# A change to a kernel

A Trainium2 kernel in raw Bass. Each change is traced through the code before it is run; then its result is given, and at the end why.

## The inputs

From the reference program:

~~~python
kernel_name = 'mk_decoder_postln_d2_seqx_r2_49fa31'
~~~

The reference program's inputs, by name, type and shape:

~~~text
x: float32 [2, 2048, 512]
ctx_1024: float32 [2, 77, 512]
L0_attn_A: float32 [512, 16, 16]
L0_attn_Bp: float32 [512, 16]
L0_attn_Cp: float32 [512, 16]
L0_attn_Dp: float32 [512]
L0_attn_Wg: float32 [512, 512]
L0_attn_bg: float32 [512]
L0_attn_gamma: float32 [512]
L0_attn_beta: float32 [512]
L0_xattn_Wk: float32 [512, 512]
L0_xattn_Wv: float32 [512, 512]
L0_xattn_bv: float32 [512]
L0_xattn_Wq: float32 [512, 512]
L0_xattn_bq: float32 [512]
L0_xattn_Wo: float32 [512, 512]
L0_xattn_bo: float32 [512]
L0_ffn_w_gate: float32 [1536, 512]
L0_ffn_w_up: float32 [1536, 512]
L0_ffn_w_down: float32 [512, 1536]
L1_attn_in_proj_w: float32 [2048, 512]
L1_attn_conv_w: float32 [1024, 1, 4]
L1_attn_conv_b: float32 [1024]
L1_attn_x_proj_w: float32 [33, 1024]
L1_attn_dt_proj_w: float32 [1024, 1]
L1_attn_dt_proj_b: float32 [1024]
L1_attn_A_log: float32 [16]
L1_attn_D: float32 [1024]
L1_attn_out_proj_w: float32 [512, 1024]
L1_attn_ln_g: float32 [1024]
L1_attn_ln_b: float32 [1024]
L1_xattn_Wq: float32 [512, 512]
L1_xattn_bq: float32 [512]
L1_xattn_Wk: float32 [512, 512]
L1_xattn_bk: float32 [512]
L1_xattn_Wv: float32 [512, 512]
L1_xattn_bv: float32 [512]
L1_xattn_Wo: float32 [512, 512]
L1_xattn_bo: float32 [512]
L1_ffn_rhs: float32 [512, 512]
~~~

## The kernel

This version passes the check below. Parts that the changes do not touch are left out, as marked.

~~~python
from contextlib import ExitStack
import numpy as np
import concourse.bass as bass
from concourse import mybir
ALU = mybir.AluOpType
ACT = mybir.ActivationFunctionType
AX = mybir.AxisListType
F32 = mybir.dt.float32
BF16 = mybir.dt.bfloat16
B, L, D = 2, 2048, 512
T = B * L
P = 128
# ... lines 13 to 20 left out
GB = 4
# ... lines 22 to 28 left out
        for sem in self.sems:
# ... lines 30 to 35 left out
    def sb(self, name, shape, dt=F32):
        return self.ctx.enter_context(self.nc.sbuf_tensor(f"{self.stage}_{name}", shape, dt))
    def ps(self, name, shape, dt=F32):
        return self.ctx.enter_context(self.nc.psum_tensor(f"{self.stage}_{name}", shape, dt))
    def sem(self, name, free=0):
        self.sems.append(self.nc.alloc_semaphore(name=f"{self.stage}_{name}"))
        if free:
            self.free[self.sems[-1].name] = free
        return self.sems[-1]
def gate_stage(nc, x_t, wg_t, bg, xgp):
    NT = 512
    with ExitStack() as ctx:
        s = Scope(nc, ctx, "gate")
        w = s.sb("w", [P, KD, D])
        bias = s.sb("bias", [P, KD])
# ... lines 51 to 60 left out
        def _(sp):
            sp.dma_start(w[:], wg_t.rearrange("(k p) e -> p k e", p=P)).then_inc(w_in, 16)
            sp.dma_start(bias[:], bg).then_inc(w_in, 16)
# ... lines 64 to 84 left out
        def _(act):
            act.wait_ge(w_in, 33)
            with act.Fori(0, T // NT // 2) as i:
                for u in range(2):
                    act.wait_ge(prod, 1 + i * (2 * KD))
                    for e in range(KD):
                        act.wait_ge(mm, 1 + i * (2 * KD) + (u * KD + e + 1))
                        nc.scalar.activation(g[:, u, e], ps[:, u, e], ACT.Sigmoid,
                                             bias=bias[:, e:e + 1]).then_inc(gated, 1)
# ... lines 94 to 109 left out
def powers_stage(nc, a_pk, b_pk, c_pk, dp_pk, e0, mask, ident, keep, hp_d):
    HB = G // GB
    NS = 4
    with ExitStack() as ctx:
# ... lines 114 to 218 left out
        def _(dve):
            dve.wait_ge(cst, 1 + 16 * 7)
            with dve.Fori(0, HB // NS) as i:
# ... lines 222 to 237 left out
                for u in range(NS):
                    dve.wait_ge(h_mm[u], 1 + i + 1)
                    hb = bass.ds((i * NS + u) * GB, GB)
                    nc.vector.scalar_tensor_tensor(out=h[:, hb], in0=ps1[:, u, :, 64], scalar=e0s[:, 0:1], in1=dp[:, hb],
                                                   op0=ALU.add, op1=ALU.add).then_inc(h_ok[u], 1)
def ssm_stage(nc, xgp, keep, hp_d, mask, ident, ygp):
    HB = G // GB
    with ExitStack() as ctx:
# ... lines 246 to 249 left out
        bd = s.sb("bd", [P, 2, 2, GB, P])
# ... lines 251 to 298 left out
        def _(pool):
            pool.wait_ge(cst, 33)
            with pool.Fori(0, HB // 2) as i:
                for u in range(2):
                    pool.wait_ge(kmm[u], 1 + i * LV)
                    expand(nc.gpsimd, bd[:, u, 1], keep["bk"][:, bass.ds((i * 2 + u) * GB, GB)], msk[:]).then_inc(bdr[u], 1)
                    expand(nc.gpsimd, bd[:, u, 0], keep["pw"][:, 0, bass.ds((i * 2 + u) * GB, GB)], msk[:]).then_inc(bdr[u], 1)
                for l in range(1, LV):
                    for u in range(2):
# ... lines 308 to 311 left out
                        expand(nc.gpsimd, bd[:, u, l % 2], keep["pw"][:, l, bass.ds((i * 2 + u) * GB, GB)], msk[:]).then_inc(bdr[u], 1)
        @block.vector
        def _(dve):
            dve.wait_ge(cst, 33)
            dve.wait_ge(toep, 1 + 16 * TAU)
            with dve.Fori(0, HB // 2) as i:
# ... lines 318 to 321 left out
                for l in range(LV):
                    for u in range(2):
# ... lines 324 to 331 left out
                        nc.vector.tensor_tensor(sv, sv, kv, ALU.add).then_inc(kad[u], 1)
        @block.tensor
        def _(pe):
            pe.wait_ge(cst, 33)
            with pe.Fori(0, HB // 2) as i:
                for u in range(2):
                    pe.wait_ge(bdr[u], 1 + i * (LV + 1) + 1)
                    pe.wait_ge(yev[u], 1 + i)
                    for g in range(GB):
                        last = nc.tensor.transpose(psa[:, u, g, 0:P], bd[:, u, 1, g], idn[:])
# ... lines 342 to 348 left out
                for l in range(LV):
                    for u in range(2):
# ... lines 351 to 355 left out
                        for g in range(GB):
                            sv = S[:, u, g].rearrange("p (b j) -> p b j", b=B)
                            kv = psb[:, u, g].rearrange("p (b j) -> p b j", b=B)
                            last = nc.tensor.matmul(kv[:, :, sh:], bd[:, u, l % 2, g], sv[:, :, 0:NJ - sh], start=True, stop=True)
# ... lines 360 to 369 left out
def context_stage(nc, ctx_t, w, rows, keep, ident):
    with ExitStack() as ctx:
# ... lines 372 to 425 left out
        def _(act):
# ... lines 427 to 429 left out
            for e in range(KD):
                last = nc.scalar.activation(vp[:, e], ps[:, 4 + e, 0:NC], ACT.Identity, bias=bv0[:, e:e + 1])
            last.then_inc(ev, 1)
            act.wait_ge(mm, 4)
            for e in range(KD):
                last = nc.scalar.activation(keep["k1"][:, e], ps[:, e, 0:NC], ACT.Identity, bias=bk1[:, e:e + 1])
# ... lines 436 to 445 left out
class Norms:
# ... lines 447 to 462 left out
    def take_root(self, nc, act, i, eps):
        act.wait_ge(self.aggr, 1 + i * NU + NU)
        nc.scalar.activation(self.sd[:], self.mv[:, :, 1], ACT.Sqrt, bias=eps).then_inc(self.root, 1)
    def apply(self, nc, out, src, u):
        return nc.vector.tensor_scalar(out, src, self.mv[:, u, 0:1], self.rs[:, u:u + 1], ALU.subtract, ALU.mult)
def attn0_stage(nc, ygp, x_d, gamma, beta, bo, ident, keep, x2_d, amax_d):
    SC = float(D) ** -0.5
    with ExitStack() as ctx:
# ... lines 471 to 490 left out
        names = ["cst", "set", "yin0", "yin1", "xin0", "xin1", "ytr", "aok", "agm", "abt", "sum", "x1ok", "xtr", "xte", "sc", "mxo", "nmo",
                 "ex", "rpo", "prn", "ptr", "pte", "vo", "res", "x2ok", "amo", "st", "out", "seen"]
# ... lines 493 to 498 left out
        NB = T // P // NU
# ... lines 500 to 510 left out
        def blocks(eng, front, pair, back):
# ... lines 512 to 516 left out
            back(NB - 1, 1)
# ... lines 518 to 550 left out
        def _(pool):
# ... lines 552 to 555 left out
            with pool.Fori(0, NB) as i:
                for u in range(NU):
# ... lines 558 to 560 left out
                    nc.gpsimd.tensor_tensor(a[:, u], a[:, u], bt[:], ALU.add).then_inc(q["abt"], 1)
        @block.tensor
        def _(pe):
# ... lines 564 to 581 left out
            def scores(m):
                pe.wait_ge(q["ex"], 1 + m * NU)
# ... lines 584 to 608 left out
            def back(m, v):
# ... lines 610 to 612 left out
            blocks(pe, front, pair, back)
        @block.scalar
        def _(act):
# ... lines 616 to 620 left out
            def exps(m):
                act.wait_ge(q["nmo"], 1 + m + 1)
                for u in range(NU):
                    nc.scalar.activation(pr[:, u], sps[:, u * LC:(u + 1) * LC], ACT.Exp, bias=nm[:, u:u + 1], scale=SC, accum_out=sm[:, u:u + 1]).then_inc(q["ex"], 1)
# ... lines 625 to 632 left out
            def pair(n, m, v, more):
                na.take_root(nc, act, n, eps[:])
                copy_x1(m)
                exps(m)
# ... lines 637 to 639 left out
            def back(m, v):
                copy_x1(m)
                exps(m)
                copy_probs(m)
                nd.take_root(nc, act, m, eps[:])
            blocks(act, front, pair, back)
        @block.vector
        def _(dve):
# ... lines 648 to 656 left out
            def add_x(n, v):
                for u in range(NU):
                    dve.wait_ge(q["abt"], 1 + n * NU + u + 1)
                    dve.wait_ge(q[f"xin{v}"], 1 + (n - v) * (NU * 8) + NU * 16)
                    nc.vector.tensor_tensor(a[:, u], a[:, u], x[:, v, u], ALU.add).then_inc(q["sum"], 1)
# ... lines 662 to 673 left out
            def normalise(m):
                dve.wait_ge(q["ex"], 1 + m * NU + NU)
# ... lines 676 to 679 left out
            def add_attention(m, v):
                for u in range(NU):
                    dve.wait_ge(q["vo"], 1 + m * NU + u + 1)
                    nc.vector.tensor_tensor(r2[:, u], big[:, u % 2], x1[:, v, u], ALU.add).then_inc(q["res"], 1)
# ... lines 684 to 707 left out
            def back(m, v):
# ... lines 709 to 712 left out
            blocks(dve, front, pair, back)
# ... lines 714 to 717 left out
TB = 512
def weights_stage(nc, w_up, w_gate, w_down, ident, upT, gateT, downT):
    with ExitStack() as ctx:
        s = Scope(nc, ctx, "wq")
        idn = s.sb("idn", [P, P])
        NB = 2
# ... lines 724 to 742 left out
        def _(dve):
            for n in range(len(tiles)):
# ... lines 745 to 755 left out
                nc.vector.tensor_scalar(w[:, b], w[:, b], MAGIC, MAGIC, ALU.add, ALU.subtract).then_inc(t2, 1)
# ... lines 757 to 770 left out
        def _(act):
            for n, (_, dst, j) in enumerate(tiles):
                for q in range(3):
# ... lines 774 to 776 left out
                    if n < 8:
                        o = dst[:, :, (3 * j + q) * P:(3 * j + q + 1) * P]
                    else:
                        o = dst[:, 4 * q:4 * q + 4, j * P:(j + 1) * P]
# ... lines 781 to 806 left out
def up_gate_stage(nc, scx, x2_d, amx_d, ident, upT, gateT, up_d, gate_d, amu_d, amg_d):
    with ExitStack() as ctx:
# ... lines 809 to 822 left out
        NB = T // TB
# ... lines 824 to 826 left out
        def _(sp):
            xs.load(sp, amx_d)
            sp.dma_start(idn[:], ident).then_inc(cst, 16)
            with sp.Fori(0, NB // 2) as i:
# ... lines 831 to 833 left out
                for v in range(2):
                    for m in range(M):
                        n = v * M + m
                        dst = (up_d, gate_d)[m % 2].rearrange("(h p) t -> h p t", p=P)[m // 2]
                        sp.wait_ge(ev, 1 + i * (2 * M) + n + 1)
                        sp.wait_ge(mxd, 1 + i * (2 * M) + n + 1)
                        sp.dma_start(dst[:, bass.ds((i * 2 + v) * TB, TB)], o[:, n % NO]).then_inc(st[n % NO], 16)
# ... lines 841 to 849 left out
        def _(dve):
            xs.dve_part(nc, dve)
            dve.wait_ge(xs.ok, 2)
            with dve.Fori(0, NB // 2) as i:
                dve.wait_ge(xin, 1 + i * 32 + 32)
                for v in range(2):
                    nc.vector.tensor_scalar(x[:, v], x[:, v], xs.mul, MAGIC, ALU.mult, ALU.add).then_inc(qa, 1)
                    dve.wait_ge(qa, 1 + i * 2 + v + 1)
                    nc.vector.tensor_scalar(x[:, v], x[:, v], MAGIC, None, ALU.subtract).then_inc(qb, 1)
# ... lines 859 to 890 left out
        def _(act):
            act.wait_ge(xs.ok, 2)
            with act.Fori(0, NB // 2) as i:
# ... lines 894 to 898 left out
                for v in range(2):
                    for m in range(M):
# ... lines 901 to 903 left out
                        nc.scalar.activation(o[:, n % NO], ps[:, n % 6], ACT.Copy, scale=xs.s).then_inc(ev, 1)
CW_ = 2048
NT_ = HB_ * T // CW_
def gate_chain_stage(nc, scx, gate_d, amg_d, g2_d, am2_d):
    NB = 4
    with ExitStack() as ctx:
# ... lines 910 to 937 left out
        def _(pool):
            nc.gpsimd.memset(magic[:], -MAGIC).then_inc(mset, 1)
            gs.pool_part(nc, pool)
            with pool.Fori(0, NI) as i:
                for u in range(NB):
                    pool.wait_ge(sg, 1 + i * NB + u + 1)
                    pool.sem_inc(seen)
                    nc.gpsimd.tensor_scalar(z[:, u], z[:, u], 65536.0, MAGIC, ALU.mult, ALU.add).then_inc(b1, 1)
        @block.scalar
        def _(act):
            act.wait_ge(mset, 2)
            with act.Fori(0, NI) as i:
                for u in range(NB):
                    act.wait_ge(a1, 1 + i * NB + u + 1)
                    nc.scalar.activation(g[:, u], g[:, u], ACT.Identity, bias=magic[:]).then_inc(a2, 1)
                    act.wait_ge(a2, 1 + i * NB + u + 1)
                    act.wait_ge(st[u], 1 + i * 16)
                    nc.scalar.activation(z[:, u], g[:, u], ACT.Sigmoid, scale=gs.s).then_inc(sg, 1)
# ... lines 956 to 961 left out
        def _(dve):
            gs.dve_part(nc, dve)
            dve.wait_ge(gs.ok, 2)
            def round_gate(i, u):
                dve.wait_ge(gin[u], 1 + i * 16 + 16)
                nc.vector.tensor_scalar(g[:, u], g[:, u], gs.mul, MAGIC, ALU.mult, ALU.add).then_inc(a1, 1)
            def multiply(i, u):
                dve.wait_ge(b1, 1 + i * NB + u + 1)
                nc.vector.tensor_scalar(z[:, u], z[:, u], MAGIC, 65535.0, ALU.subtract, ALU.min).then_inc(b2, 1)
# ... lines 971 to 981 left out
def product_stage(nc, scx, g2_d, up_d, am2_d, amu_d, o_d, amo_d):
    NB = 4
    with ExitStack() as ctx:
# ... lines 985 to 1016 left out
        def _(pool):
# ... lines 1018 to 1021 left out
            with pool.Fori(0, NI) as i:
                for u in range(NB):
                    pool.wait_ge(zin[u], 1 + i * 16 + 16)
                    pool.sem_inc(seen)
                    nc.gpsimd.tensor_scalar(z[:, u], z[:, u], us.mul, MAGIC, ALU.mult, ALU.add).then_inc(b1, 1)
        @block.scalar
        def _(act):
            act.wait_ge(mset, 2)
            def unmagic(i, u):
                act.wait_ge(a1, 1 + i * NB + u + 1)
                nc.scalar.activation(g[:, u], g[:, u], ACT.Identity, bias=magic[:]).then_inc(a2, 1)
# ... lines 1033 to 1045 left out
        def _(dve):
# ... lines 1047 to 1051 left out
            def round_gate(i, u):
                dve.wait_ge(gin[u], 1 + i * 16 + 16)
                nc.vector.tensor_scalar(g[:, u], g[:, u], s2.mul, MAGIC, ALU.mult, ALU.add).then_inc(a1, 1)
            def multiply(i, u):
                dve.wait_ge(a2, 1 + i * NB + u + 1)
                dve.wait_ge(b1, 1 + i * NB + u + 1)
                nc.vector.scalar_tensor_tensor(out=z[:, u], in0=z[:, u], scalar=MAGIC, in1=g[:, u], op0=ALU.subtract, op1=ALU.mult).then_inc(pr, 1)
# ... lines 1059 to 1067 left out
def down_stage(nc, scx, o_d, amo_d, downT, x2_d, x3_d):
    with ExitStack() as ctx:
# ... lines 1070 to 1103 left out
        def _(dve):
# ... lines 1105 to 1108 left out
            def round_o(n, v):
                dve.wait_ge(oin, 1 + n * 16 + 16)
                nc.vector.tensor_scalar(o[:, v], o[:, v], os_.mul, MAGIC, ALU.mult, ALU.add).then_inc(a1, 1)
                dve.wait_ge(a1, 1 + n + 1)
                nc.vector.tensor_scalar(o[:, v], o[:, v], MAGIC, None, ALU.subtract).then_inc(a2, 1)
            def finish(n, v):
                dve.wait_ge(xin, 1 + n * 16 + 16)
                for u in range(NU):
                    dve.wait_ge(mm, 1 + 2 * NU + n * NU + u + 1)
                    nc.vector.scalar_tensor_tensor(out=x[:, u], in0=ps[:, v, u], scalar=os_.s, in1=x[:, u], op0=ALU.mult, op1=ALU.add).then_inc(res, 1)
# ... lines 1119 to 1150 left out
                act.dma_start(yr[bass.ds(i, 1)].rearrange("n p a d -> (n p) a d"), y[:]).then_inc(st, 16)
            act.wait_ge(st, 1 + NI * 16)
def dram(nc, name, shape, dt=F32):
    return nc.dram_tensor(name, shape, dt, kind="Internal").ap()
def ffn_layer(nc, w_up, w_gate, w_down, ident, x2_d, amx_d, x3_d):
    with ExitStack() as ctx:
        s = Scope(nc, ctx, "ffn")
        scx = s.sb("scx", [P, 10])
        upT, gateT, downT = s.sb("upT", [P, KD, HID]), s.sb("gateT", [P, KD, HID]), s.sb("downT", [P, HB_, D])
        up_d, gate_d, g2_d, o_d = [dram(nc, f"ffn_{n}", [HID, T]) for n in ("up_d", "gate_d", "g2_d", "o_d")]
        amu, amg = [dram(nc, f"ffn_{n}", [P, T // TB, HB_]) for n in ("amu", "amg")]
        am2, amo = [dram(nc, f"ffn_{n}", [P, NT_]) for n in ("am2", "amo")]
        weights_stage(nc, w_up, w_gate, w_down, ident, upT, gateT, downT)
        up_gate_stage(nc, scx, x2_d, amx_d, ident, upT, gateT, up_d, gate_d, amu, amg)
        amu, amg = [a.rearrange("p n h -> p (n h)") for a in (amu, amg)]
        gate_chain_stage(nc, scx, gate_d, amg, g2_d, am2)
        product_stage(nc, scx, g2_d, up_d, am2, amu, o_d, amo)
        down_stage(nc, scx, o_d, amo, downT, x2_d, x3_d)
DI = 1024
CB = DI // P
NS = 16
NX = 2 * NS + 1
def inner_stage(nc, x3_d, ident, win_t, conv_w, conv_b, xp_t, dtw, dtb, a_log, sel_b, keepA, viol, u_d, dt_d, w_d, xd_d, xt_d):
    NB = T // TB
    with ExitStack() as ctx:
        s = Scope(nc, ctx, "in")
        idn = s.sb("idn", [P, P])
        win = s.sb("win", [P, KD, DI])
        cw, cb = s.sb("cw", [P, CB, 4]), s.sb("cb", [P, CB])
        xp = s.sb("xp", [P, CB, NX])
        wd, bd = s.sb("wd", [P, CB]), s.sb("bd", [P, CB])
        isb = s.sb("isb", [NX, P])
        one = s.sb("one", [1, P])
        al = s.sb("al", [P, NS])
        x = s.sb("x", [P, 4, D])
        xt = s.sb("xt", [P, KD, TB])
# ... lines 1187 to 1193 stand in the diff
        q3, r3 = s.sb("q3", [P, 3]), s.sb("r3", [P, 3])
        um, vb, eb, hb_ = s.sb("um", [P, CB]), s.sb("vb", [P, 2, CB]), s.sb("eb", [P, CB]), s.sb("hb", [P, 2, CB])
        slow, fast = s.sb("slow", [P, 1]), s.sb("fast", [P, 1])
        ps = s.ps("ps", [P, 2, TB])
        ac = s.ps("ac", [P, 2, TB])
# ... lines 1199 to 1205 stand in the diff
        dst, wst = [[s.sem(f"{n}{c}") for c in range(CB)] for n in ("dst", "wst")]
        s.start()
        block = ctx.enter_context(nc.Block())
        xr = x3_d.rearrange("(n a p) d -> n p a d", a=4, p=P)
        xt_v = xt_d.rearrange("(k p) t -> p k t", p=P)
        u_v = u_d.rearrange("(c p) t -> p c t", p=P)
        RG = KD + CB
        LB = 3
        @block.sync
        def _(sp):
            sp.dma_start(idn[:], ident).then_inc(idl, 16)
            sp.dma_start(x[:], xr[0]).then_inc(xin, 16)
# ... lines 1218 to 1245 stand in the diff
                sp.wait_ge(t, 1 + NB // 2 * 16)
            for c in range(CB):
                sp.wait_ge(dst[c], 1 + NB * 16)
                sp.wait_ge(wst[c], 1 + NB * 16)
        @block.tensor
        def _(pe):
            pe.wait_ge(idl, 17)
            pe.wait_ge(ones, 2)
            def transposes(n):
                pe.wait_ge(xin, 1 + n * 16 + 16)
                for k in range(KD):
                    r = n * RG + k
                    pe.wait_ge(rev, 1 + max(r - 1, 0))
                    for a in range(4):
                        last = nc.tensor.transpose(ps[:, r % 2, a * P:(a + 1) * P], x[:, a, k * P:(k + 1) * P], idn[:])
                    last.then_inc(rmm, 1)
                pe.wait_ge(rev, 1 + n * RG + KD)
            def project(n, c):
                r = n * RG + KD + c
                pe.wait_ge(rev, 1 + r - 1)
                for k in range(KD):
                    last = nc.tensor.matmul(ps[:, r % 2], win[:, k, c * P:(c + 1) * P], xt[:, k], start=(k == 0), stop=(k == KD - 1))
                last.then_inc(rmm, 1)
            def x_proj(m):
                pe.wait_ge(uok, 1 + m * CB + CB)
                pe.wait_ge(rl, 1 + m * CB)
                pe.wait_ge(ab, 1 + m * CB)
                for c in range(CB):
                    last = nc.tensor.matmul(px[0:NX], xp[:, c], u[:, m % 2, c], start=(c == 0), stop=(c == CB - 1))
                last.then_inc(xdm, 1)
            def spread_dt(m):
                pe.wait_ge(xde, 1 + m + 1)
                nc.tensor.matmul(px[:], one[:], xd[0:1], start=True, stop=True).then_inc(pdm, 1)
            for n in range(NB + 1):
                m = n - 1
                if n < NB:
                    transposes(n)
                    if n == 0:
                        pe.wait_ge(cst, 1 + 8 * 16)
                    project(n, 0)
                if m >= 0:
                    x_proj(m)
                if n < NB:
                    project(n, 1)
                if m >= 0:
                    spread_dt(m)
                if n < NB:
                    for c in range(2, CB):
                        project(n, c)
        @block.scalar
        def _(act):
            def copy_xt(n):
                act.wait_ge(xts, 1 + n * 16)
                for k in range(KD):
                    r = n * RG + k
                    act.wait_ge(rmm, 1 + r + 1)
                    nc.scalar.copy(xt[:, k], ps[:, r % 2]).then_inc(rev, 1)
            def copy_xi(n, c):
                r = n * RG + KD + c
                act.wait_ge(rmm, 1 + r + 1)
                act.wait_ge(cv, 1 + max(n - 1, 0) * CB + (c + 1 if n else 0))
                if n + 1 < NB and n + 1 != NB // B:
                    nc.scalar.copy(xi[:, (n + 1) % 2, c, 0:3], ps[:, r % 2, TB - 3:TB]).then_inc(halo, 1)
                elif n + 1 < NB:
                    act.sem_inc(halo)
                nc.scalar.copy(xi[:, n % 2, c, 3:], ps[:, r % 2]).then_inc(rev, 1)
            def copy_xd(m):
                act.wait_ge(xdm, 1 + m + 1)
                act.wait_ge(xst, 1 + m * 16)
                act.wait_ge(xr_, 1 + 2 * m)
                act.wait_ge(pdm, 1 + m)
                nc.scalar.copy(xd[:], px[0:NX]).then_inc(xde, 1)
            def exps(m, cs):
                act.wait_ge(pdm, 1 + m + 1)
                for c in cs:
# ... lines 1321 to 1328 stand in the diff
            def logs(m, cs):
                for c in cs:
# ... lines 1331 to 1337 stand in the diff
                    if c == 0 and n > 1:
                        act.wait_ge(ust[n % 2], 1 + n // 2 * 16)
                        act.wait_ge(xdm, 1 + n - 1)
# ... lines 1341 to 1366 stand in the diff
                    act.wait_ge(bl, 2)
                    nc.scalar.activation(vb[:, 1], eb[:], ACT.Ln, bias=1.0).then_inc(bl, 1)
        @block.gpsimd
        def _(pool):
            nc.gpsimd.memset(one[:], 1.0).then_inc(ones, 1)
# ... lines 1372 to 1405 stand in the diff
            nc.vector.tensor_scalar(al[:], al[:], 5.0, None, ALU.min).then_inc(nok, 1)
            nc.vector.memset(xi[:, 0, :, 0:3], 0.0).then_inc(halo, CB)
            dve.wait_ge(ak, 2)
            nc.vector.tensor_scalar(keepA[:], al[:], -1.0, None, ALU.mult).then_inc(nok, 1)
            dve.wait_ge(nok, 3)
            nc.vector.tensor_reduce(slow[:], keepA[:], AX.X, ALU.max).then_inc(nok, 1)
            nc.vector.tensor_reduce(fast[:], keepA[:], AX.X, ALU.min).then_inc(nok, 1)
            def conv(n, c):
                i = n * CB + c
                dve.wait_ge(rev, 1 + n * RG + KD + c + 1)
                dve.wait_ge(cv, 1 + max(i - 1, 0))
                dve.wait_ge(halo, 1 + n * CB + c + 1)
                a = ac[:, c % 2]
                nc.vector.tensor_scalar(a, xi[:, n % 2, c, 3:], cw[:, c, 3:4], cb[:, c:c + 1], ALU.mult, ALU.add).then_inc(cvc, 1)
                for k in range(3):
                    dve.wait_ge(cvc, 1 + 3 * i + k + 1)
                    if k == 2:
                        dve.wait_ge(uok, 1 + (i - CB + 1 if n else 0))
                    o = nc.vector.scalar_tensor_tensor(out=a if k < 2 else acc[:, c], in0=xi[:, n % 2, c, k:k + TB], scalar=cw[:, c, k:k + 1], in1=a,
                                                       op0=ALU.mult, op1=ALU.add)
                    o.then_inc(cvc if k < 2 else cv, 1)
            def extremes(m):
                dve.wait_ge(xde, 1 + m + 1)
                nc.vector.tensor_reduce(xmx[:, m:m + 1], xd[:], AX.X, ALU.max).then_inc(xr_, 1)
                nc.vector.tensor_reduce(xmn[:, m:m + 1], xd[:], AX.X, ALU.min).then_inc(xr_, 1)
            def largest_u(m, h):
                cs = slice(h * (CB // 2), (h + 1) * (CB // 2))
                dve.wait_ge(uok, 1 + m * CB + CB)
                nc.vector.tensor_reduce(mxu[:, m, cs], u[:, m % 2, cs], AX.X, ALU.max, apply_absolute_value=True).then_inc(umd, 1)
            def dts(m, cs):
                for c in cs:
# ... lines 1437 to 1447 stand in the diff
                dve.wait_ge(bq, 2)
                nc.vector.tensor_reduce(q3[0:1, 0:1], xmx[0:1], AX.X, ALU.max).then_inc(bq, 1)
                nc.vector.tensor_scalar(xmn[:], xmn[:], -1.0, None, ALU.mult).then_inc(bv, 1)
                dve.wait_ge(bv, 2)
                nc.vector.tensor_reduce(q3[0:1, 1:2], xmn[0:1], AX.X, ALU.max).then_inc(bq, 1)
                nc.vector.tensor_tensor(xmx[:], xmx[:], xmn[:], ALU.max).then_inc(bv, 1)
                nc.vector.tensor_reduce(um[:], mxu[:].rearrange("p n c -> p c n"), AX.X, ALU.max).then_inc(bv, 1)
                dve.wait_ge(bv, 4)
                nc.vector.tensor_scalar(xmx[:], xmx[:], isb[:, 0:1], None, ALU.mult).then_inc(ak, 1)
                dve.wait_ge(ak, 3)
                nc.vector.tensor_reduce(q3[0:NX, 2:3], xmx[:], AX.X, ALU.max).then_inc(bq, 1)
            def bounds():
                dve.wait_ge(br, 4)
                nc.vector.tensor_scalar(vb[:, 0], wd[:], r3[:, 0:1], None, ALU.mult).then_inc(ak, 1)
                nc.vector.tensor_scalar(vb[:, 1], wd[:], r3[:, 1:2], -1.0, ALU.mult, ALU.mult).then_inc(ak, 1)
                dve.wait_ge(ak, 5)
                nc.vector.tensor_tensor(vb[:, 0], vb[:, 0], vb[:, 1], ALU.max).then_inc(ak, 1)
                dve.wait_ge(ak, 6)
                nc.vector.tensor_tensor(vb[:, 0], vb[:, 0], bd[:], ALU.add).then_inc(bv, 1)
                nc.vector.tensor_scalar(slow[:], slow[:], -1.0, 1e-30, ALU.mult, ALU.max).then_inc(nok, 1)
                dve.wait_ge(nok, 6)
                nc.vector.reciprocal(slow[:], slow[:]).then_inc(nok, 1)
                dve.wait_ge(nok, 7)
                dve.wait_ge(bl, 3)
                nc.vector.tensor_scalar(eb[:], vb[:, 1], 1.00001, 1e-4, ALU.mult, ALU.max).then_inc(ak, 1)
                dve.wait_ge(ak, 7)
                nc.vector.tensor_scalar(eb[:], eb[:], 10.0, None, ALU.min).then_inc(ak, 1)
                dve.wait_ge(ak, 8)
                nc.vector.scalar_tensor_tensor(out=hb_[:, 0], in0=eb[:], scalar=slow[:, 0:1], in1=um[:], op0=ALU.add, op1=ALU.mult).then_inc(ak, 1)
                nc.vector.tensor_tensor(hb_[:, 1], eb[:], um[:], ALU.mult).then_inc(ak, 1)
                dve.wait_ge(ak, 10)
                nc.vector.tensor_reduce(viol[:, 0:2], hb_[:], AX.X, ALU.max).then_inc(ak, 1)
                dve.wait_ge(ak, 11)
                nc.vector.tensor_scalar(viol[:, 0:1], viol[:, 0:1], r3[:, 2:3], 99.9, ALU.mult, ALU.is_gt).then_inc(ak, 1)
                nc.vector.tensor_scalar(viol[:, 1:2], viol[:, 1:2], r3[:, 2:3], 9.99, ALU.mult, ALU.is_gt).then_inc(ak, 1)
# ... lines 1483 to 1513 stand in the diff
            bounds()
I32 = mybir.dt.int32
EXP_LOW = 2.0611536224385579e-09
TC = 1024
def scan_stage(nc, keepA, viol, ident, win_t, dt_d, w_d, xd_d, xt_d, y_d, z_d):
    NCH = T // TC
    CPB = NCH // B
    NU_ = NCH * CB * NS
    CU = CB * NS
    RX, RZ = 4, 4
    with ExitStack() as ctx:
        s = Scope(nc, ctx, "sc")
        idn = s.sb("idn", [P, P])
        Bm, Cm = s.sb("Bm", [P, NS, TC]), s.sb("Cm", [P, NS, TC])
        dt, w = s.sb("dt", [P, 2, TC]), s.sb("w", [P, 2, TC])
        X = s.sb("X", [P, RX, TC])
        Z = s.sb("Z", [P, RZ, TC])
        H = s.sb("H", [P, TC])
        xz, wz, zo = s.sb("xz", [P, KD, TB]), s.sb("wz", [P, KD, P]), s.sb("zo", [P, TB])
        yo = s.sb("yo", [P, TC])
        hc = s.sb("hc", [P, CU])
        tmp = s.sb("tmp", [P, 1])
        fl, fa, fi = s.sb("fl", [P, 1]), s.sb("fa", [P, 1]), s.sb("fi", [P, 1], I32)
        A = s.ps("A", [P, 2, TC])
        yp = s.ps("yp", [P, TC])
        zp = s.ps("zp", [P, 2, TB])
        cst, f1, f2, f3, ex, db, sn, cd, yev, yst, zm, zev, zst, seen = [
            s.sem(n) for n in ("cst", "f1", "f2", "f3", "ex", "db", "sn", "cd", "yev", "yst", "zm", "zev", "zst", "seen")]
        cp, mm, hcs = s.sem("cp", free=2), s.sem("mm", free=RZ), s.sem("hcs", free=8)
        bc = [s.sem(f"bc{n}") for n in range(NS)]
        din = [s.sem(f"din{n}") for n in range(2)]
        xin, wzi = [[s.sem(f"{n}{q}") for q in range(KD)] for n in ("xin", "wzi")]
        s.start()
        block = ctx.enter_context(nc.Block())
        def place(k):
            i, c, n = k // CU, k // NS % CB, k % NS
# ... lines 1550 to 1560 left out
        def _(sp):
            sp.dma_start(idn[:], ident).then_inc(cst, 16)
            def load_dt_w(j):
                i, c = divmod(j, CB)
                cols = slice(i * TC, (i + 1) * TC)
                sp.dma_start(dt[:, j % 2], dt_d[c * P:(c + 1) * P, cols]).then_inc(din[j % 2], 16)
                sp.dma_start(w[:, j % 2], w_d[c * P:(c + 1) * P, cols]).then_inc(din[j % 2], 16)
            def load_b_c(i, n):
                cols = slice(i * TC, (i + 1) * TC)
                sp.dma_start(Bm[:, n], xd_d[1 + n:2 + n, cols].partition_broadcast(P)).then_inc(bc[n], 16)
                sp.dma_start(Cm[:, n], xd_d[1 + NS + n:2 + NS + n, cols].partition_broadcast(P)).then_inc(bc[n], 16)
# ... lines 1572 to 1583 left out
            for k in range(NU_):
                i, c, n = place(k)
                j, t, q = k // NS, k // UZ, k // 2 % KD
                if n == 0 and j and j + 1 < NCH * CB:
                    sp.wait_ge(ex, 1 + j * NS)
# ... lines 1589 to 1630 left out
        def _(act):
            def decay(k):
# ... lines 1633 to 1637 left out
                nc.scalar.activation(A[:, k % 2], dt[:, j % 2], ACT.Exp, scale=keepA[:, n:n + 1]).then_inc(ex, 1)
# ... lines 1639 to 1695 left out
        def _(dve):
# ... lines 1697 to 1702 left out
            with dve.If(flag == 0):
                for k in range(NU_):
# ... lines 1705 to 1707 left out
                    dve.wait_ge(ex, 1 + k + 1)
# ... lines 1709 to 1714 left out
                    nc.vector.tensor_tensor_scan(h if on_pool(n) else a, a, X[:, k % RX], 0.0 if first else hc[:, k % CU:k % CU + 1], ALU.mult, ALU.add).then_inc(sn, 1)
# ... lines 1716 to 1720 left out
            with dve.If(flag == 1):
                with dve.Fori(0, B) as b:
                    for r in range(CPB):
                        with dve.Fori(0, CB) as c:
                            for n in range(NS):
# ... lines 1726 to 1729 left out
                                dve.wait_ge(ex, 1 + k + 1)
# ... lines 1731 to 1743 left out
                                else:
                                    nc.vector.scalar_tensor_tensor(out=tmp[:], in0=a[:, 0:1], scalar=hc[:, bass.ds(c * NS + n, 1)], in1=x[:, 0:1], op0=ALU.mult, op1=ALU.add)
                                    dve.drain()
                                    nc.vector.tensor_scalar(h[:, 0:1], tmp[:], 100.0, -100.0, ALU.min, ALU.max)
                                with dve.Fori(1, TC) as t:
                                    dve.drain()
                                    nc.vector.scalar_tensor_tensor(out=tmp[:], in0=a[:, bass.ds(t, 1)], scalar=h[:, bass.ds(t - 1, 1)], in1=x[:, bass.ds(t, 1)], op0=ALU.mult, op1=ALU.add)
# ... lines 1751 to 1759 left out
def outer_stage(nc, ln_g, ln_b, skip, wout_t, y_d, u_d, z_d, x3_d, x4_d):
    with ExitStack() as ctx:
# ... lines 1762 to 1778 left out
        NB = T // TB
# ... lines 1780 to 1782 left out
        def blocks(eng, front, pair, back):
# ... lines 1784 to 1788 left out
            back(NB - 1, 1)
        @block.sync
        def _(sp):
# ... lines 1792 to 1827 left out
            def back(m, v):
                load_x(m)
                store(m)
            blocks(sp, front, pair, back)
# ... lines 1832 to 1876 left out
        def _(act):
            act.wait_ge(q["cst"], 1 + 16 * 6)
            def front(n, v):
# ... lines 1880 to 1886 left out
                nc.scalar.activation(rt[:, 0], pm[:, 1], ACT.Sqrt, bias=eps[:]).then_inc(q["sd"], 1)
                for c in range(CB):
                    act.wait_ge(q["nr"], 1 + n * CB + c + 1)
                    nc.scalar.activation(y[:, v, c], y[:, v, c], ACT.Identity, bias=bc[:, c:c + 1], scale=gc[:, c:c + 1]).then_inc(q["gb"], 1)
# ... lines 1891 to 1895 left out
        def _(dve):
            def centre(n, v):
                dve.wait_ge(q["mm"], 1 + n + 1)
                nc.vector.tensor_tensor(y[:, v], y[:, v], pm[:, 0].unsqueeze(1).broadcast_to([P, CB, TB]), ALU.subtract).then_inc(q["ctr"], 1)
            def scale_skip(n, v):
# ... lines 1901 to 1907 left out
                for c in range(CB):
                    dve.wait_ge(q["gb"], 1 + n * CB + c + 1)
                    nc.vector.scalar_tensor_tensor(out=y[:, v, c], in0=u[:, c], scalar=dc[:, c:c + 1], in1=y[:, v, c], op0=ALU.mult, op1=ALU.add).then_inc(q["du"], 1)
            def residual(m, tiles):
                dve.wait_ge(q["xin"], 1 + m * 16 + 16)
                for a in tiles:
                    dve.wait_ge(q["om"], 1 + m * NU + a + 1)
                    nc.vector.tensor_tensor(x[:, a], po[:, a], x[:, a], ALU.add).then_inc(q["res"], 1)
# ... lines 1916 to 1932 left out
            def back(m, v):
                residual(m, range(NU))
                norm(m)
            blocks(dve, front, pair, back)
NH, HD = 16, 32
HB4 = P // HD
def final_stage(nc, x4_d, ident, wq, bq, wo_, bo, rhs_t, keep, out_d):
    SC = 1.0 / float(np.sqrt(np.float32(HD)))
    HK = HB4 * LC
    with ExitStack() as ctx:
# ... lines 1943 to 1965 left out
        names = ("cst", "set", "zero", "keys", "w1", "w2", "w4", "w5", "wt", "wte", "xin", "xtr", "xte", "qm", "qe", "sc", "mxo", "sub", "ex", "smo",
                 "rpo", "prn", "ptr", "pte", "vals", "pv", "ate", "om", "res", "x5ok", "la", "lb", "lc", "qa", "qk", "qtr", "qte",
# ... lines 1968 to 1971 left out
        NB = T // TB
# ... lines 1973 to 1979 left out
        def blocks(front, pair, back, eng):
# ... lines 1981 to 1985 left out
            back(NB - 1, 1)
# ... lines 1987 to 2023 left out
        def _(pe):
# ... lines 2025 to 2115 left out
            def back(m, v):
# ... lines 2117 to 2119 left out
            blocks(front, pair, back, pe)
        @block.scalar
        def _(act):
# ... lines 2123 to 2127 left out
            def queries(n):
# ... lines 2129 to 2131 left out
                for e in range(KD):
                    act.wait_ge(q["qm"], 1 + n * KD + e + 1)
                    nc.scalar.activation(qt[:, e], big[:, e], ACT.Identity, bias=bqs[:, e:e + 1]).then_inc(q["qe"], 1)
            def exps(n, a):
                act.wait_ge(q["sub"], 1 + n * (NU * KD) + a * KD + KD)
                nc.scalar.activation(pr[:, a % 2], pr[:, a % 2], ACT.Exp, scale=SC).then_inc(q["ex"], 1)
# ... lines 2138 to 2153 left out
            def pair(n, m, v, more):
                exps(n, 0)
                exps(n, 1)
                turned(n, 0)
                turned(n, 1)
                exps(n, 2)
                exps(n, 3)
# ... lines 2161 to 2173 left out
            def back(m, v):
# ... lines 2175 to 2177 left out
            blocks(front, pair, back, act)
        @block.vector
        def _(dve):
            dve.wait_ge(q["cst"], 1 + 16 * 6)
            nc.vector.tensor_reduce(rs_[:], q5[:], AX.X, ALU.max, apply_absolute_value=True).then_inc(q["w1"], 1)
            dve.wait_ge(q["w1"], 2)
            nc.vector.tensor_scalar(rs_[:], rs_[:], 1e-12, 1.0 / 127.0, ALU.max, ALU.mult).then_inc(q["w1"], 1)
            dve.wait_ge(q["w1"], 3)
            nc.vector.reciprocal(ri[:], rs_[:]).then_inc(q["w1"], 1)
            dve.wait_ge(q["w1"], 4)
            for e in range(KD):
                nc.vector.tensor_scalar(q5[:, e], q5[:, e], ri[:, e:e + 1], MAGIC, ALU.mult, ALU.add).then_inc(q["w2"], 1)
            dve.wait_ge(q["w2"], 1 + KD)
            nc.vector.tensor_scalar(q5[:], q5[:], MAGIC, None, ALU.subtract).then_inc(q["w5"], 1)
# ... lines 2192 to 2195 left out
            for g in range(HB4):
                rows = slice(g * HD, (g + 1) * HD)
# ... lines 2198 to 2200 left out
            def less_max(n, a):
# ... lines 2202 to 2208 left out
                for j in range(KD):
                    nc.vector.tensor_tensor(pv[:, j], sv[:, j], m4[:, j].unsqueeze(2).broadcast_to([P, HB4, LC]), ALU.subtract).then_inc(q["sub"], 1)
            def sums(n, a):
                dve.wait_ge(q["ex"], 1 + n * NU + a + 1)
                nc.vector.tensor_reduce(sm[:, a % 2], pr[:, a % 2], AX.X, ALU.add).then_inc(q["smo"], 1)
                dve.wait_ge(q["smo"], 1 + n * NU + a + 1)
                nc.vector.reciprocal(rp[:, a % 2], sm[:, a % 2]).then_inc(q["rpo"], 1)
            def residual(m, v):
                for a in range(NU):
                    dve.wait_ge(q["om"], 1 + m * NU + a + 1)
                    nc.vector.tensor_tensor(r5[:, a], big[:, a], x[:, v, a], ALU.add).then_inc(q["res"], 1)
            def norm_round(m):
# ... lines 2221 to 2231 left out
                nc.vector.tensor_scalar(ls[:], lm[:], 1e-12, 1.0 / 127.0, ALU.max, ALU.mult).then_inc(q["lb"], 1)
                dve.wait_ge(q["lb"], 1 + m + 1)
                nc.vector.reciprocal(li[:], ls[:]).then_inc(q["lc"], 1)
                dve.wait_ge(q["lc"], 1 + m + 1)
                for a in range(NU):
                    nc.vector.tensor_scalar(q5[:, a], x5[:, a], li[:, a:a + 1], MAGIC, ALU.mult, ALU.add).then_inc(q["qa"], 1)
                for a in range(NU):
                    dve.wait_ge(q["qa"], 1 + m * NU + a + 1)
                    nc.vector.tensor_scalar(q5[:, a], q5[:, a], MAGIC, None, ALU.subtract).then_inc(q["qk"], 1)
            def finish(m):
# ... lines 2242 to 2244 left out
                for a in range(NU):
                    dve.wait_ge(q["ia"], 1 + m * NU + a + 1)
                    nc.vector.tensor_tensor(q5[:, a], q5[:, a], x5[:, a], ALU.add).then_inc(q["ib"], 1)
# ... lines 2248 to 2267 left out
            def back(m, v):
# ... lines 2269 to 2271 left out
            blocks(lambda n, v: pair(n, None, v, True), pair, back, dve)
def build(nc, x_d, x_t, ctx_t, w, ident, mask, e0, sel, out_d):
    with ExitStack() as ctx:
        sb = lambda n, sh: ctx.enter_context(nc.sbuf_tensor("keep_" + n, sh, F32))
# ... lines 2276 to 2341 left out
~~~

## The check

Each version is built for the chip and then run in the instruction-level simulator with its race detector on. The run must end, and the outputs must be finite and agree with the reference within bounds. A version can fail by a data race, a semaphore race, a deadlock, NaN or inf, wrong values, a read of memory that it has not written, or a refusal by the build. The simulator fills memory that was never written with NaN and refuses most reads of bytes that still belong to an earlier tile.

## Change 1, to the kernel above

~~~diff
--- before.py
+++ after.py
@@ -1187,7 +1187,8 @@
         xi = s.sb("xi", [P, 2, CB, TB + 3])
         acc = s.sb("acc", [P, CB, TB])
         u = s.sb("u", [P, 2, CB, TB])
-        E, Wm, V, Wp = [s.sb(n, [P, CB, TB]) for n in ("E", "Wm", "V", "Wp")]
+        E = s.sb("E", [P, CB, TB])
+        Wm, V = s.sb("Wm", [P, 2, CB, TB]), s.sb("V", [P, 2, CB, TB])
         xd = s.sb("xd", [NX, TB])
         mxu = s.sb("mxu", [P, NB, CB])
         xmx, xmn = s.sb("xmx", [NX, NB]), s.sb("xmn", [NX, NB])
@@ -1199,7 +1200,7 @@
         px = s.ps("px", [P, TB])
         lb = s.ps("lb", [P, 3, TB])
         cst, idl, ones, xin, rmm, rev, xic, cvc, cv, halo = [s.sem(n) for n in ("cst", "idl", "ones", "xin", "rmm", "rev", "xic", "cvc", "cv", "halo")]
-        uok, xdm, xde, pdm, ab, rl, ex, w1, r0, pt1 = [s.sem(n) for n in ("uok", "xdm", "xde", "pdm", "ab", "rl", "ex", "w1", "r0", "pt1")]
+        uok, xdm, xde, pdm, ab, rl, ex, p1, w1, r0, pt1 = [s.sem(n) for n in ("uok", "xdm", "xde", "pdm", "ab", "rl", "ex", "p1", "w1", "r0", "pt1")]
         ln, ds, dtk, wk, xr_, umd, xst, xts = [s.sem(n) for n in ("ln", "ds", "dtk", "wk", "xr", "umd", "xst", "xts")]
         ust = [s.sem("ust0"), s.sem("ust1")]
         nok, ak, bq, br, bv, bl, hz = [s.sem(n) for n in ("nok", "ak", "bq", "br", "bv", "bl", "hz")]
@@ -1218,28 +1219,27 @@
             for t, v in ((win, win_t.rearrange("(k p) e -> p k e", p=P)[:, :, 0:DI]), (cw, conv_w), (cb, conv_b), (xp, xp_t), (wd, dtw),
                          (bd, dtb), (al, a_log), (isb, sel_b)):
                 sp.dma_start(t[:], v).then_inc(cst, 16)
-            for n in range(NB + 1):
-                m = n - 1
-                cols, back = slice(n * TB, (n + 1) * TB), slice(m * TB, (m + 1) * TB)
+            for n in range(NB + 2):
+                m, l = n - 1, n - 2
+                cols, back, last = [slice(i * TB, (i + 1) * TB) for i in (n, m, l)]
                 if n < NB:
                     sp.wait_ge(rev, 1 + n * RG + KD)
                     sp.dma_start(xt_v[:, :, cols], xt[:]).then_inc(xts, 16)
                     if n + 1 < NB:
                         sp.wait_ge(rmm, 1 + n * RG + KD)
                         sp.dma_start(x[:], xr[n + 1]).then_inc(xin, 16)
-                if m >= 0:
+                if 0 <= m < NB:
+                    sp.wait_ge(uok, 1 + m * CB + CB)
+                    sp.dma_start(u_v[:, :, back], u[:, m % 2]).then_inc(ust[m % 2], 16)
                     sp.wait_ge(xde, 1 + m + 1)
                     sp.dma_start(xd_d[:, back], xd[:]).then_inc(xst, 16)
+                if l >= 0:
                     for c in range(CB):
-                        sp.wait_ge(dtk, 1 + m * CB + c + 1)
-                        sp.dma_start(dt_d[c * P:(c + 1) * P, back], Wm[:, c]).then_inc(dst[c], 16)
-                if n < NB:
-                    sp.wait_ge(uok, 1 + n * CB + CB)
-                    sp.dma_start(u_v[:, :, cols], u[:, n % 2]).then_inc(ust[n % 2], 16)
-                if m >= 0:
+                        sp.wait_ge(dtk, 1 + l * CB + c + 1)
+                        sp.dma_start(dt_d[c * P:(c + 1) * P, last], Wm[:, l % 2, c]).then_inc(dst[c], 16)
                     for c in range(CB):
-                        sp.wait_ge(wk, 1 + m * CB + c + 1)
-                        sp.dma_start(w_d[c * P:(c + 1) * P, back], Wp[:, c]).then_inc(wst[c], 16)
+                        sp.wait_ge(wk, 1 + l * CB + c + 1)
+                        sp.dma_start(w_d[c * P:(c + 1) * P, last], V[:, l % 2, c]).then_inc(wst[c], 16)
             for t in (xst, xts):
                 sp.wait_ge(t, 1 + NB * 16)
             for t in ust:
@@ -1321,8 +1321,8 @@
                     act.wait_ge(pt1, 1 + max(m - 1, 0) * CB + (c + 1 if m else 0))
                     nc.scalar.activation(E[:, c], px[:], ACT.Abs, scale=wd[:, c:c + 1], bias=bd[:, c:c + 1]).then_inc(ab, 1)
                 for c in cs:
-                    act.wait_ge(ds, 1 + max(m - 1, 0) * CB + (c + 1 if m else 0))
-                    nc.scalar.activation(V[:, c], px[:], ACT.Relu, scale=wd[:, c:c + 1], bias=bd[:, c:c + 1]).then_inc(rl, 1)
+                    act.wait_ge(wst[c], 1 + max(m - 1, 0) * 16)
+                    nc.scalar.activation(V[:, m % 2, c], px[:], ACT.Relu, scale=wd[:, c:c + 1], bias=bd[:, c:c + 1]).then_inc(rl, 1)
                 for c in cs:
                     act.wait_ge(ab, 1 + m * CB + c + 1)
                     nc.scalar.activation(E[:, c], E[:, c], ACT.Exp, scale=-1.0).then_inc(ex, 1)
@@ -1331,7 +1331,7 @@
                     i = m * CB + c
                     act.wait_ge(w1, 1 + i + 1)
                     act.wait_ge(dtk, 1 + max(i - LB + 1, 0))
-                    nc.scalar.activation(lb[:, i % LB], Wm[:, c], ACT.Ln, bias=1.0).then_inc(ln, 1)
+                    nc.scalar.activation(lb[:, i % LB], Wm[:, m % 2, c], ACT.Ln, bias=1.0).then_inc(ln, 1)
             def silus(n):
                 for c in range(CB):
                     act.wait_ge(cv, 1 + n * CB + c + 1)
@@ -1341,26 +1341,28 @@
                         act.wait_ge(wk, 1 + (n - 1) * CB)
                         act.wait_ge(umd, 1 + (n - 1) * 2)
                     nc.scalar.activation(u[:, n % 2, c], acc[:, c], ACT.Silu).then_inc(uok, 1)
-            for n in range(NB + 1):
-                m = n - 1
+            for n in range(NB + 2):
+                m, l = n - 1, n - 2
                 if n < NB:
                     copy_xt(n)
                 if n == 0:
                     act.wait_ge(nok, 2)
                     nc.scalar.activation(al[:], al[:], ACT.Exp).then_inc(ak, 1)
-                if m >= 0:
+                if 0 <= m < NB:
                     silus(m)
                 if n < NB:
                     copy_xi(n, 0)
-                if m >= 0:
+                if l >= 0:
+                    logs(l, (0, 1, 2, 3))
+                if 0 <= m < NB:
                     copy_xd(m)
                 for c in range(1, CB):
                     if n < NB:
                         copy_xi(n, c)
-                    if m >= 0 and c <= 4:
-                        exps(m, (2 * c - 2, 2 * c - 1))
-                    if m >= 0 and c >= 5:
-                        logs(m, ((0, 1, 2), (3, 4, 5), (6, 7))[c - 5])
+                    if l >= 0 and c in (1, 2):
+                        logs(l, (2 * c + 2, 2 * c + 3))
+                    if 0 <= m < NB and c in (3, 4, 5, 6):
+                        exps(m, (2 * c - 6, 2 * c - 5))
                 if n == NB:
                     act.wait_ge(bv, 5)
                     nc.scalar.activation(eb[:], vb[:, 0], ACT.Exp).then_inc(bl, 1)
@@ -1372,34 +1374,42 @@
             nc.gpsimd.memset(q3[:], -3.0e38).then_inc(bq, 1)
             def one_plus(m, c):
                 pool.wait_ge(ex, 1 + m * CB + c + 1)
-                pool.wait_ge(dst[c], 1 + m * 16)
-                pool.wait_ge(wk, 1 + max(m - 1, 0) * CB + (c + 1 if m else 0))
-                nc.gpsimd.tensor_scalar(Wm[:, c], E[:, c], 1.0, -1.0, ALU.add, ALU.add).then_inc(w1, 1)
+                pool.wait_ge(dst[c], 1 + max(m - 1, 0) * 16)
+                pool.wait_ge(wk, 1 + max(m - 2, 0) * CB + (c + 1 if m > 1 else 0))
+                nc.gpsimd.tensor_scalar(Wm[:, m % 2, c], E[:, c], 1.0, 1.0, ALU.mult, ALU.add).then_inc(p1, 1)
+            def less_one(m, c):
+                pool.wait_ge(p1, 1 + m * CB + c + 1)
+                nc.gpsimd.tensor_scalar(Wm[:, m % 2, c], Wm[:, m % 2, c], 1.0, -1.0, ALU.mult, ALU.add).then_inc(w1, 1)
             def lost(m, c):
                 pool.wait_ge(w1, 1 + m * CB + c + 1)
-                nc.gpsimd.tensor_tensor(E[:, c], E[:, c], Wm[:, c], ALU.subtract).then_inc(r0, 1)
+                nc.gpsimd.tensor_tensor(E[:, c], E[:, c], Wm[:, m % 2, c], ALU.subtract).then_inc(r0, 1)
             def relu_plus(m, c):
                 pool.wait_ge(r0, 1 + m * CB + c + 1)
                 pool.wait_ge(rl, 1 + m * CB + c + 1)
-                nc.gpsimd.tensor_tensor(V[:, c], V[:, c], E[:, c], ALU.add).then_inc(pt1, 1)
-            for n in range(1, NB + 1):
-                m = n - 1
-                for c in range(3):
-                    one_plus(m, c)
-                for c in range(CB):
-                    if c + 3 < CB:
-                        one_plus(m, c + 3)
-                    lost(m, c)
-                    relu_plus(m, c)
-                if n == NB:
+                nc.gpsimd.tensor_tensor(V[:, m % 2, c], V[:, m % 2, c], E[:, c], ALU.add).then_inc(pt1, 1)
+            def times_u(l, c):
+                pool.wait_ge(dtk, 1 + l * CB + c + 1)
+                pool.wait_ge(uok, 1 + l * CB + c + 1)
+                nc.gpsimd.tensor_tensor(V[:, l % 2, c], Wm[:, l % 2, c], u[:, l % 2, c], ALU.mult).then_inc(wk, 1)
+            for n in range(1, NB + 2):
+                m, l = n - 1, n - 2
+                if l >= 0:
+                    for c in range(CB):
+                        times_u(l, c)
+                if m < NB:
+                    for c in range(CB):
+                        one_plus(m, c)
+                        if c:
+                            lost(m, c - 1)
+                        less_one(m, c)
+                        if c:
+                            relu_plus(m, c - 1)
+                    lost(m, CB - 1)
+                    relu_plus(m, CB - 1)
+                if m == NB - 1:
                     pool.wait_ge(bq, 5)
                     for j in range(3):
                         nc.gpsimd.partition_all_reduce(r3[:, j:j + 1], q3[:, j:j + 1], P, bass.bass_isa.ReduceOp.max).then_inc(br, 1)
-                for c in range(CB):
-                    pool.wait_ge(dtk, 1 + m * CB + c + 1)
-                    pool.wait_ge(uok, 1 + m * CB + c + 1)
-                    pool.wait_ge(wst[c], 1 + m * 16)
-                    nc.gpsimd.tensor_tensor(Wp[:, c], Wm[:, c], u[:, m % 2, c], ALU.mult).then_inc(wk, 1)
         @block.vector
         def _(dve):
             dve.wait_ge(cst, 1 + 8 * 16)
@@ -1437,11 +1447,11 @@
                     i = m * CB + c
                     dve.wait_ge(ln, 1 + i + 1)
                     dve.wait_ge(pt1, 1 + i + 1)
-                    nc.vector.tensor_tensor(lb[:, i % LB], lb[:, i % LB], V[:, c], ALU.add).then_inc(ds, 1)
+                    nc.vector.tensor_tensor(lb[:, i % LB], lb[:, i % LB], V[:, m % 2, c], ALU.add).then_inc(ds, 1)
                 for c in cs:
                     i = m * CB + c
                     dve.wait_ge(ds, 1 + i + 1)
-                    nc.vector.tensor_scalar(Wm[:, c], lb[:, i % LB], 1e-4, 10.0, ALU.max, ALU.min).then_inc(dtk, 1)
+                    nc.vector.tensor_scalar(Wm[:, m % 2, c], lb[:, i % LB], 1e-4, 10.0, ALU.max, ALU.min).then_inc(dtk, 1)
             def gather_bounds():
                 dve.wait_ge(xr_, 1 + 2 * NB)
                 dve.wait_ge(umd, 1 + 2 * NB)
@@ -1483,31 +1493,26 @@
                 nc.vector.tensor_scalar(viol[:, 2:3], fast[:], -1.999, None, ALU.is_lt).then_inc(ak, 1)
                 dve.wait_ge(ak, 14)
             for n in range(NB):
-                m = n - 1
-                if n > 1:
-                    dts(n - 2, (5, 6, 7))
+                m, l = n - 1, n - 2
                 if n == NB // B:
                     dve.wait_ge(cv, 1 + n * CB)
                     nc.vector.memset(xi[:, n % 2, :, 0:3], 0.0).then_inc(hz, 1)
                     dve.wait_ge(hz, 2)
                 for c in range(CB):
                     conv(n, c)
-                    if m >= 0:
+                    if l >= 0 and c in (0, 1, 2):
+                        dts(l, ((0, 1), (4, 5), (6, 7))[c])
                         if c == 0:
-                            largest_u(m, 0)
-                            largest_u(m, 1)
-                        if c == 1:
-                            extremes(m)
-                        if c == 5:
-                            dts(m, (0, 1))
-                        if c == 6:
-                            dts(m, (2, 3))
-                        if c == 7:
-                            dts(m, (4,))
-            dts(NB - 2, (5, 6, 7))
-            extremes(NB - 1)
+                            dts(l, (2, 3))
+                    if m >= 0 and c in (3, 4):
+                        largest_u(m, c - 3)
+                    if m >= 0 and c == 5:
+                        extremes(m)
+            for c in range(0, CB, 2):
+                dts(NB - 2, (c, c + 1))
             largest_u(NB - 1, 0)
             largest_u(NB - 1, 1)
+            extremes(NB - 1)
             gather_bounds()
             for c in range(CB):
                 dts(NB - 1, (c,))
~~~

### Trace

1. The diff, in order.
 - SBUF: `Wp` goes; `Wm` and `V` become `[P, 2, CB, TB]`; `E` stays single.
 - Semaphores: `p1` is added.
 - SP: the loop runs to `NB + 2`; u and xd stores use block m = n-1, dt and w stores use l = n-2, and w is stored from `V[:, l % 2, c]`.
 - Act `exps`: Relu into `V[:, m % 2, c]`, with the `ds` wait replaced by `wst[c]`.
 - Act `logs`: reads `Wm[:, m % 2, c]`.
 - Act loop: `NB + 2` trips, logs for l before exps for m.
 - Pool: `one_plus` is split into `one_plus` and `less_one`; `times_u` writes V; the loop is reordered and the all-reduce's condition is now `m == NB - 1`.
 - DVE: `dts` indices and order, `largest_u`, `extremes`, and the tail.

2. Space. NB = 4096/512 = 8 and CB = 8, so a `[CB, TB]` fp32 block is 16384 bytes. The large tiles are win 16384, x 8192, xt 8192, xi 32960, acc 16384, u 32768, E 16384, Wm 32768, V 32768 and xd 2048. With the small ones the stage reaches 202272 bytes. The Trainium skill gives about 208 KiB usable, 212992 bytes. The persistent `keep_` sizes are left out, but `scan_stage`, which passes beside them, holds about 201744 bytes. The difference is some 528 bytes, so a refusal is not indicated.

3. Arithmetic of the split. `E*1 + 1` is stored as fp32, then `*1 - 1` is applied; this rounds as the old `(E + 1) - 1` did. `less_one` waits `p1 >= 1 + m*CB + c + 1`, `lost` waits `w1`, and `relu_plus` waits `r0` and `rl`. All are on SBUF, which is legal for GpSimd.

4. Reuse of Wm. Does `one_plus(m, c)` overwrite block m-2 too early? For m = 2 it waits `dst[c] >= 17` (dt store of block 0 landed) and `wk >= 1 + c + 1` (`times_u(0, c)` done). For m = 7 it waits `dst[c] >= 97`, six stores, blocks 0 to 5. The Ln read of the old slot precedes `ln`, `ds` and `dtk`, which precede the store. Closed.

5. Reuse of V. Relu for block m waits `wst[c] >= 1 + (m-1)*16`, the w stores of blocks 0 to m-2. `times_u(l, c)` overwrites V after `dtk`, which the DVE raises only after the `ds` of the add that reads V. The store waits `wk`. Closed.

6. Reuse of u. `silus(n)` waits `wk >= 1 + (n-1)*CB`, so `times_u` is done through block n-2, plus `ust`, `xdm` and `umd >= 1 + (n-1)*2`. For n = 2 these name block 0. Act meets `silus(n)` in trip n+1, and logs for block n-2 were in trip n. No race and no cycle here.

7. Middle trip, n = 4, l = 2, m = 3. Act runs `silus(3)`, `copy_xi(4,0)`, then logs 0 to 3 of block 2. Log 3 needs `dtk` of c = 0, that is `dts(2,(0,1))`, after `conv(4,0)`, which from Act's trip 4 needs only `copy_xi(4,0)` and `silus(3)`. Logs 4 and 5 follow `copy_xi(4,1)`; log 5 needs dtk of c = 2, given by `dts(2,(2,3))`. Log 7 needs c = 4, given by `dts(2,(4,5))` after `conv(4,1)`. The steady state advances. Pool runs `times_u(2)` first; its `dtk` depends on `w1` and `pt1` of Pool's previous trip, so that too advances.

8. Last trips. Act's loop is now `for n in range(NB + 2)`, and trip 9 holds only `logs(7, ...)`: n = 9, m = 8, l = 7. In trip 8 (n == NB), m = 7 and l = 6: `silus(7)`, logs of block 6, `copy_xd(7)` and exps of block 7 run. The context lines still follow inside that trip: `if n == NB:` then `act.wait_ge(bv, 5)`. Who brings `bv` to 5?

9. The increments of `bv`, from the initial 1 that the `1 +` waits imply: the scaling of `xmn` makes 2, the max into `xmx` 3, the reduce into `um` 4 (matching `dve.wait_ge(bv, 4)`). These are in `gather_bounds`. The fourth is in `bounds()`: `nc.vector.tensor_tensor(vb[:, 0], vb[:, 0], bd[:], ALU.add).then_inc(bv, 1)`, making 5. No other printed line increments it.

10. Where does the DVE reach `bounds()`? Its tail is `gather_bounds()`, then `for c in range(CB): dts(NB - 1, (c,))`, then `bounds()`. `dts(7,(0,))` waits `ln >= 1 + 56 + 1 = 58`. By the end of trip 8 Act has issued logs for blocks 0 to 6, so `ln` stands at 57. The 58th value comes from `logs(7, (0, 1, 2, 3))`, in Act's trip 9, behind `act.wait_ge(bv, 5)`.

11. The cycle is therefore closed: Act waits for `bv` = 5 from `bounds()`, and the DVE waits before `bounds()` for `ln` = 58 from Act. ScalarE and VectorE queues are strict FIFO per the Trainium skill's PSUM page, so neither skips ahead. In the old loop n == NB was the last trip, and its logs of block 7 stood in the c loop before the `bv` wait, so the order was sound there.

12. Could another engine break it? Pool's all-reduce at `m == NB - 1` waits `bq >= 5`, which `gather_bounds` raises from 2 through 5, and brings `br` to 4; this only frees the wait inside `bounds()`. Pool then stops in `times_u(7)` on `dtk`, and SP stops in trip 9 on the same `dtk`. Nothing increments `ln` or `bv`.

13. Forecast. Buffer reuse holds under the printed waits, and no fault is seen earlier in the run. The cross wait between `bv` and `ln` arises on every schedule at the end of the inner stage, so a hang is expected.

Verdict before the run: it deadlocks (chance of passing: 3 in 100).

### Result

The version failed with a semaphore race.

~~~text
SemaphoreRace: SP (I-7815) increments semaphore 146:in_wst0 from 17 to 33 and is not ordered after Activation (I-9058)'s wait for it >= 17, which can be met by SP (I-7775) (incremented it to 17) and also by this update: on hardware the wait may pass after either.
~~~

## Trying a fix

Activation's wait on `in_wst0` for at least 17 is `act.wait_ge(wst[c], 1 + max(m - 1, 0) * 16)` at m = 2, c = 0. SP's update to 17 is the `w_d` store of block 0, and the update from 17 to 33 is that of block 1. Store 1 waits only for `wk` of `times_u(1, 0)`, which needs `dtk` and `uok` of block 1 but nothing from `exps(2, ...)`. Two stores in flight can also fill the count together. The change set this off by letting the wait trail by one store. `dst[c]` has the same slip: `one_plus(2, c)` waits for 17 while the store of block 1 may raise it. Ordering each store after the increments counted cures this; an SP wait on the store's own semaphore supplies that for both, at the only issuer. Steps 8 to 11 find a separate deadlock behind this; the `bv` wait moves past `logs(7, ...)`.

~~~diff
--- before.py
+++ after.py
@@ -1237,7 +1237,9 @@
                     for c in range(CB):
                         sp.wait_ge(dtk, 1 + l * CB + c + 1)
+                        sp.wait_ge(dst[c], 1 + l * 16)
                         sp.dma_start(dt_d[c * P:(c + 1) * P, last], Wm[:, l % 2, c]).then_inc(dst[c], 16)
                     for c in range(CB):
                         sp.wait_ge(wk, 1 + l * CB + c + 1)
+                        sp.wait_ge(wst[c], 1 + l * 16)
                         sp.dma_start(w_d[c * P:(c + 1) * P, last], V[:, l % 2, c]).then_inc(wst[c], 16)
             for t in (xst, xts):
@@ -1364,5 +1366,5 @@
                     if 0 <= m < NB and c in (3, 4, 5, 6):
                         exps(m, (2 * c - 6, 2 * c - 5))
-                if n == NB:
+                if n == NB + 1:
                     act.wait_ge(bv, 5)
                     nc.scalar.activation(eb[:], vb[:, 0], ACT.Exp).then_inc(bl, 1)
~~~

Before store l, SP sees all 16 * l increments of that semaphore, so the next update follows every increment that Activation or Pool counted. The added waits name only stores already issued and cannot close a cycle. In trip 9 Activation issues all logs of block 7 before waiting for `bv`, so `dts` can finish and `bounds()` can run. No buffer or semaphore is added. The remaining risk is another fault hidden by the early stop, which is modest. Chance of passing: 88 in 100.

The patched version passed the check.

The pass confirms that the two hunks together leave no reported race and let the run end; it tests none alone, and the patched version was not run on a chip. "Store 1 waits only for `wk`" is too narrow: SP's queue first waits for `uok`, `xde` and `dtk`, none needing `exps(2, ...)`. The patch cures both faults, but gives up overlap of successive stores of one `c`, and holds later work in SP's queue.

## Why change 1 failed

The deciding rule comes from the Trainium skill's DMA page: up to sixteen engines each post +1 independently, so two in-flight DMAs that share a semaphore can together fill a count short of their total, and such a count does not tell whose data has landed.

The old code had one store per `c` in flight: `pool.wait_ge(wst[c], 1 + m * 16)` preceded each rewrite of `Wp`, and `pool.wait_ge(dst[c], 1 + m * 16)` each rewrite of `Wm`. On a chip Relu could overwrite `V[:, 0, c]` while its store still reads it; harm is possible, not run.

The second fault has its own rule: a wait in an in-order queue must not stand before work on which its increment depends. The old loop kept it, since the logs of the last block preceded the wait for `bv`.

The trace in hindsight. Step 5 is the false step: "Relu for block m waits `wst[c] >= 1 + (m-1)*16`, the w stores of blocks 0 to m-2." It took the value for those stores alone and never asked which other store could raise it. The order that step 1 itself lists, logs for l before exps for m, shows that block m-1's store can be in flight by then. Step 4 errs alike in reading `dst[c] >= 17` as "dt store of block 0 landed". Step 13's "Buffer reuse holds" falls with both, and so does its "no fault is seen earlier in the run".

The deadlock of steps 8 to 11 recounts correctly, and step 12 finds no way out of it. It is a second fault that the first result did not reach, because the race at block 2 is met first. The patched version moves the wait for `bv` to trip 9, behind the logs of block 7, and its run ended; no run had that deadlock alone.

To carry over. When a buffer that DMAs store from is doubled and its wait is relaxed by one block, check whether a later store on the same semaphore can be issued before that wait. If it can, and its issue is not ordered after the increments that the wait counts either, the count no longer identifies which store landed.
